# A change to a kernel

A Trainium2 kernel in raw Bass. Each change is traced through the code before it is run; then its result is given, and at the end why.

## The inputs

From the reference program:

~~~python
kernel_name = 'mk_adj_ffn_d1_adj_r2_6c1e4a'
~~~

The reference program's inputs, by name, type and shape:

~~~text
x: float32 [2048, 512]
adj: float32 [2048, 2048]
L0_gnn_W_seq: float32 [512, 512]
L0_gnn_a1: float32 [32]
L0_gnn_a2: float32 [32]
L0_gnn_W_out: float32 [512, 512]
L0_gnn_b_out: float32 [512]
L0_ffn_g1: float32 [512]
L0_ffn_w_qkv: float32 [512, 1536]
L0_ffn_w_o: float32 [512, 512]
L0_ffn_g2: float32 [512]
L0_ffn_w_router: float32 [512, 8]
L0_ffn_w1: float32 [8, 512, 1024]
L0_ffn_w2: float32 [8, 1024, 512]
~~~

## The kernel

This version passes the check below. Parts that the changes do not touch are left out, as marked.

~~~python
from contextlib import ExitStack
import concourse.bass as bass
import numpy as np
from concourse import mybir
F32 = mybir.dt.float32
F32R = mybir.dt.float32r
BF16 = mybir.dt.bfloat16
I32 = mybir.dt.int32
U32 = mybir.dt.uint32
ALU = mybir.AluOpType
ACT = mybir.ActivationFunctionType
AX = mybir.AxisListType.X
ds = bass.ds
P = 128
N, D = 2048, 512
T = N // P
KD = D // P
H, DH = 16, 32
# ... lines 19 to 21 left out
class Stage:
    def __init__(self, nc, name):
        self.nc, self.name, self.ctx = nc, name, ExitStack()
    def __enter__(self):
        self.ctx.__enter__()
        return self
    def __exit__(self, *a):
        return self.ctx.__exit__(*a)
    def sb(self, name, shape, dt=F32):
        return self.ctx.enter_context(self.nc.sbuf_tensor(f"{self.name}_{name}", shape, dt))
    def ps(self, name, shape, dt=F32):
        return self.ctx.enter_context(self.nc.psum_tensor(f"{self.name}_{name}", shape, dt))
class Link:
    def __init__(self, eng, sem):
        self.eng, self.sem, self.n = eng, sem, 0
    def __call__(self, ins):
        self.n += 1
        ins.then_inc(self.sem, 1)
        self.eng.wait_ge(self.sem, self.n)
    def restart(self):
        self.eng.sem_clear(self.sem)
        self.n = 0
def stage_sequence(nc, sem, keep, x, adj, w_seq, a1, a2):
    seq, adjT, s1, s2 = keep["seq"], keep["adjT"], keep["s1"], keep["s2"]
    with Stage(nc, "a") as st:
        X = keep["V"]
# ... lines 48 to 63 left out
        link, sd_ready, ve_ready = sem("a_link"), sem("a_sd_ready"), sem("a_ve_ready")
# ... lines 65 to 71 left out
        ident, ident_b = keep["ident"], keep["ident_b"]
# ... lines 73 to 75 left out
            def _(sp):
                xv = x.rearrange("(t p) d -> p t d", p=P)
                for c in range(4):
                    sp.dma_start(X[:, 4 * c:4 * c + 4, :], xv[:, 4 * c:4 * c + 4, :]).then_inc(x_in[c], 16)
                sp.dma_start(W[:, :, :], w_seq.rearrange("(k p) n -> p k n", p=P)).then_inc(w_in, 16)
                for a, dst in ((a1, arow[0]), (a2, arow[1])):
                    sp.dma_start(dst[:, :], a.partition_broadcast(P)).then_inc(a_in, 16)
                for t in range(T):
                    if t >= 2:
                        sp.wait_ge(adj_cast, t - 1)
                    sp.dma_start(adj_in[t % 2][:, :], adj[t * P:(t + 1) * P, :]).then_inc(adj_loaded[t % 2], 16)
            @block.gpsimd
            def _(pool):
                pool.memset(ident[:, :], 0.0).then_inc(consts, 1)
                pool.memset(ident_b[:, :], 0.0).then_inc(consts, 1)
                pool.wait_ge(consts, 2)
                for m in (ident, ident_b):
                    pool.affine_select(out=m[:, :], in_=m[:, :], compare_op=ALU.not_equal, fill=1.0,
                                       base=0, pattern=[[-1, P]], channel_multiplier=1).then_inc(consts, 1)
# ... lines 95 to 192 left out
def stage_factors(nc, sem, keep, uac_dram):
    s1, s2, ident = keep["s1"], keep["s2"], keep["ident"]
    fB, fD, bias, Dp = (keep[n] for n in ("B", "D", "bias", "Dp"))
    with Stage(nc, "f") as st:
# ... lines 197 to 200 left out
        M = st.sb("M", [P, H])
        sv, rest = st.sb("sv", [P, T, H]), st.sb("rest", [P, T, H])
        m = st.sb("m", [P, H, T])
        uac = st.sb("uac", [P, 3, H, T])
# ... lines 205 to 207 left out
        link, pm_ready, pmT, dg_ready, M_full = (sem("f_" + n) for n in ("link", "pm", "pmT", "dg", "M"))
# ... lines 209 to 241 left out
            def _(act):
                act.wait_ge(sv_ready, 1)
                act.activation(fD[:, :, :], sv[:, :, :], ACT.Exp, scale=ALPHA).then_inc(d_ready, 1)
                act.activation(fB[:, :, :], sv[:, :, :], ACT.Exp)
                act.wait_ge(ac_ready, 1)
                act.activation(uac[:, 1:3, :, :], uac[:, 1:3, :, :], ACT.Exp).then_inc(exp_done, 1)
            @block.tensor
            def _(pe):
                pe.wait_ge(pm_ready, 1)
                pe.transpose(p0[0:H, 0:P], pm[:, :], ident[:, :]).then_inc(pmT, 1)
                pe.wait_ge(link, 1)
                pe.wait_ge(dg_ready, 1)
                pe.matmul(p1[:, 0:H], ones[:, :], dg[:, :], start=True, stop=True).then_inc(M_full, 1)
                flat = uac[:, :, :, :].rearrange("p n h t -> p (n h t)")
                for n in range(6):
                    if n == 0:
                        pe.wait_ge(u_ready, 1)
                    if n == 2:
                        pe.wait_ge(exp_done, 1)
                    mm = pe.transpose(p2[:, n * P:(n + 1) * P], flat[:, n * P:(n + 1) * P], ident[:, :])
                mm.then_inc(turned, 1)
            @block.sync
            def _(sp):
                sp.wait_ge(rows_ready, 2)
                sp.dma_start(uac_dram.rearrange("n h (t q) -> (n h t) q", t=T).rearrange("(c r) q -> r c q", c=6),
                             rows[:, :, :]).then_inc(rows_out, 16)
                sp.wait_ge(rows_out, 16)
SPLITS = 3
TILE = 32
RELUS, MASKS = 2, 3
def stage_masks(nc, sem, keep, uac_dram, near_dram):
# ... lines 273 to 275 left out
    with Stage(nc, "m") as st:
# ... lines 277 to 280 left out
        R = work[:, :].rearrange("p (t c) -> p t c", t=T)
        U, V = st.sb("U", [P, BANK]), work[:, 0:BANK]
        S = [st.sb(f"S{i}", [P, T, SPLITS, C], BF16) for i in range(2)]
        neg = [st.sb(f"neg{i}", [P, T, SPLITS, DH], BF16) for i in range(2)]
# ... lines 285 to 291 stand in the diff
        crow = ub[1]
# ... lines 293 to 295 left out
        setup, link = sem("m_setup"), sem("m_link")
# ... lines 297 to 308 left out
        with nc.Block() as block:
            @block.gpsimd
            def _(pool):
                pool.memset(pick[:, :, :], 1.0).then_inc(setup, 1)
                pool.memset(pick3[:, :], 0.0).then_inc(setup, 1)
                pool.memset(dscale[:, :], 0.0).then_inc(setup, 1)
                for r in range(2):
                    pool.memset(den[r][:, :, :], 0.0).then_inc(setup, 1)
                pool.wait_ge(setup, 5)
                pool.affine_select(out=pick[:, :, :], in_=pick[:, :, :], compare_op=ALU.is_ge, fill=0.0, base=0,
                                   pattern=[[-TILE, 4], [0, TILE]], channel_multiplier=1).then_inc(setup, 1)
                for s in range(SPLITS):
                    pool.affine_select(out=pick3[:, :], in_=pick3[:, :], compare_op=ALU.not_equal, fill=1.0,
                                       base=-H * s, pattern=[[-1, H]], channel_multiplier=1).then_inc(setup, 1)
                    pool.wait_ge(setup, 7 + s)
                pool.affine_select(out=pick[:, :, :], in_=pick[:, :, :], compare_op=ALU.is_ge, fill=0.0, base=5,
                                   pattern=[[TILE, 4], [0, TILE]], channel_multiplier=-1).then_inc(setup, 1)
# ... lines 326 to 371 left out
            def _(act):
                for h in range(H):
                    act.wait_ge(u_in[h % 2], 16 * (h // 2) + 16)
                    for j in range(T):
                        n = h * T + j
                        if n >= RELUS:
                            act.wait_ge(mask_ready, n - RELUS + 1)
                        act.activation(step[n % RELUS][:, :], ub[h % 2][:, :], ACT.Relu, bias=bias[:, j, h:h + 1],
                                       scale=BIG).then_inc(step_ready, 1)
# ... lines 381 to 469 left out
            def _(pe):
# ... lines 471 to 489 left out
                for h in range(H):
# ... lines 491 to 519 left out
                    pe.sem_inc(full[r], 1)
                total(H - 1)
# ... lines 522 to 528 stand in the diff
    outs = lambda a, b: [("out", t) for t in range(a, b)]
    turns = lambda g: [("turn", t) for t in range(4 * g, 4 * g + 4)]
    both = lambda *pairs: [item for pair in pairs for item in pair]
# ... lines 532 to 540 left out
    with Stage(nc, "o") as st:
        Wo, Wq = st.sb("wo", [P, KD, D]), st.sb("wq", [P, KD, 3 * D])
        C, S = st.sb("cos", [P, N]), st.sb("sin", [P, N])
# ... lines 544 to 551 left out
        swap = [st.sb(f"swap{i}", [P, BANK]) for i in range(3)]
# ... lines 553 to 561 stand in the diff
        x_in = [sem(f"o_x_in{i}") for i in range(4)]
# ... lines 563 to 565 left out
        link, full, low_ready, exp_ready, ve_ready, sd_ready, xg_ready, t_full, t_ready = (
            sem("o_" + n) for n in ("link", "full", "low", "exp", "ve", "sd", "xg", "tf", "tr"))
        job_full, evicted, cos_done, rotated, hi_ready, parts_ready = (
            sem("o_" + n) for n in ("jf", "evicted", "cosd", "rotated", "hi", "parts"))
        sent = [sem(f"o_sent{i}") for i in range(2)]
        with nc.Block() as block:
# ... lines 572 to 600 left out
            def _(pool):
                def turn_cos(n):
                    m, g, c = QK[n]
                    pool.wait_ge(evicted, PLACE[("qk", n)] + 1)
                    if n >= 2:
# ... lines 606 to 613 stand in the diff
                    part = Wq[:, :, m * D:(m + 1) * D]
                    pool.tensor_tensor(part, part, gcol[:, :, None].to_broadcast([P, KD, D]), ALU.mult).then_inc(scaled[m], 1)
# ... lines 616 to 626 stand in the diff
                    act.wait_ge(rotated, n + 1)
                    if n >= 2:
                        act.wait_ge(sent[n % 2], 32 * (n // 2))
# ... lines 630 to 773 left out
def stage_attention(nc, sem, keep, parts_dram, o_dram):
    V, ident, ident_b = keep["V"], keep["ident"], keep["ident_b"]
    SCALE = float(DH) ** -0.5
    BIG = -1e30
    QUADS, G = H // 4, 4
# ... lines 779 to 787 left out
        mine = [("piece", p) for p in pieces(c)]
# ... lines 789 to 816 left out
    with Stage(nc, "t") as st:
        Q = st.sb("Q", [P, G, N], F32R)
        K = [st.sb(f"K{r}", [P, G, N], F32R) for r in range(2)]
        E = [st.sb(f"E{i}", [P, G, BANK]) for i in range(3)]
# ... lines 821 to 839 left out
        pv_done, den_done, o_copied, d_copied, entry_full, entry_read, m_ready, mT_ready, setup, link = (
            sem("t_" + n) for n in ("pv", "dend", "o_copied", "d_copied", "ef", "er", "m_ready", "mTr", "setup", "link"))
        o_sent = [sem(f"t_o_sent{i}") for i in range(2)]
        inverted, normed = sem("t_inverted"), sem("t_normed")
        with nc.Block() as block:
# ... lines 845 to 938 left out
            def _(act):
                for n in range(QUADS * NS):
                    q, s = divmod(n, NS)
                    c, kt, off = STEPS[s]
                    for z in range(2):
                        act.wait_ge(s_full[z], n + 1)
                        if n >= 3:
                            act.wait_ge(pv_done, n - 2)
                            act.wait_ge(summed[z], SUMS[(n - 3) // 2 + 1])
                        two = slice(2 * z, 2 * z + 2)
                        act.activation(E[n % 3][:, two, off:BANK], ps_s[:, two, off:BANK], ACT.Exp,
                                       scale=SCALE).then_inc(exp_done[z], 1)
                    if n >= 3 and (n - 3) % NS in END.values():
                        u = (n - 3) // NS * NC + STEPS[(n - 3) % NS][0]
                        denominators_out(act, u)
                denominators_out(act, QUADS * NC - 1)
            @block.vector
            def _(dve):
# ... lines 957 to 964 left out
                PARTS, WIDE = 4, BANK // 4
# ... lines 966 to 1028 left out
            def _(pe):
# ... lines 1030 to 1100 left out
                for q in range(QUADS):
                    for s in range(NS):
# ... lines 1103 to 1119 left out
                            denominators(n // 2 - 1)
# ... lines 1121 to 1127 stand in the diff
        oT = st.sb("oT", [P, KD, N])
# ... lines 1129 to 1138 left out
        o_in = [sem(f"r_o_in{c}") for c in range(NC)]
# ... lines 1140 to 1145 stand in the diff
            def _(sp):
                ov = o_dram.rearrange("(k p) n -> p k n", p=P)
# ... lines 1148 to 1151 left out
                sp.dma_start(W[:, :, :], w_o.rearrange("(k p) n -> p k n", p=P)).then_inc(w_in, 16)
                for c in range(1, NC):
                    load_o(c)
                sp.dma_start(grow[:, :], g2.partition_broadcast(P)).then_inc(g_in, 16)
# ... lines 1156 to 1164 stand in the diff
                    pool.wait_ge(y_ready, t + 1)
                    pool.tensor_tensor(X1[:, t, :], X1[:, t, :], Z[:, t, :], ALU.add).then_inc(res_ready, 1)
# ... lines 1167 to 1214 left out
            def _(dve):
# ... lines 1216 to 1235 left out
                dve.sem_inc(shifted, 1)
                dve.wait_ge(exp_done, 1)
                lk(dve.tensor_reduce(total[:, :, :], lg[:, :, :], AX, ALU.add))
# ... lines 1239 to 1246 stand in the diff
        G, sel, over, tie, tmp, slot = (st.sb(n, [P, T, E]) for n in ("G", "sel", "over", "tie", "tmp", "slot"))
        chosen = [st.sb(f"chosen{c}", [P, T, E]) for c in range(TOP)]
        best, place_of, weight, left = (st.sb(n, [P, T, E]) for n in ("best", "place_of", "weight", "left"))
        top = st.sb("top", [P, T, 1])
        keptb, hit = st.sb("keptb", [P, T, E], BF16), st.sb("hit", [P, T, E], BF16)
        GT, passed, line = st.sb("GT", [P, P]), st.sb("passed", [P, K, P], BF16), st.sb("line", [P, P])
        fold, same = st.sb("fold", [P, E]), st.sb("same", [P, T, E], BF16)
        number, count = st.sb("number", [P, K], I32), st.sb("count", [P, K], BF16)
# ... lines 1255 to 1273 stand in the diff
            @block.gpsimd
            def _(pool):
                for e in range(E):
                    pool.memset(place_of[:, :, e], float(E - e)).then_inc(setup, 1)
                for k in range(K):
# ... lines 1279 to 1300 stand in the diff
                wide = lambda a: a[:, :, :].to_broadcast([P, T, E])
                for c, value in enumerate((prob, left)):
# ... lines 1303 to 1307 left out
                    if c == 0:
                        lk(dve.scalar_tensor_tensor(left[:, :, :], chosen[0][:, :, :], -2.0, prob[:, :, :], ALU.mult, ALU.add))
# ... lines 1310 to 1315 stand in the diff
                lk(dve.tensor_copy(GT[:, :], ps_g[:, 0:P]))
                for n, bit in enumerate(BITS):
# ... lines 1318 to 1323 stand in the diff
                    dve.wait_ge(added, n + 1)
                    lk(dve.tensor_scalar(more[:, :], ps_c[:, 0:K], CAP - 0.5, None, ALU.is_gt))
                    with nc.allow_low_precision(reason="a count of at most three"):
                        lk(dve.tensor_reduce(steps[:, :], more[:, :], AX, ALU.add))
# ... lines 1328 to 1334 stand in the diff
                cut = ps_l[:, 0:P].rearrange("p (t e) -> p t e", e=E)
# ... lines 1336 to 1345 left out
                dve.wait_ge(placed, 1)
                lk(dve.tensor_tensor(tmp[:, :, :], ps_p[:, 0:T * E].rearrange("p (t e) -> p t e", e=E),
                                     room[:, None, :].to_broadcast([P, T, E]), ALU.is_lt))
                lk(dve.tensor_tensor(tie[:, :, :], tie[:, :, :], tmp[:, :, :], ALU.mult))
# ... lines 1350 to 1373 stand in the diff
                for n in range(len(BITS)):
                    pe.wait_ge(passed_ready, K * (n + 1))
                    pe.matmul(ps_c[:, 0:K], flat(same), count[:, :], start=True, stop=True).then_inc(added, 1)
# ... lines 1377 to 1380 left out
                for n in range(2):
                    pe.wait_ge(kept_ready, n + 1)
                    pe.matmul(ps_p[:, 0:T * E], before[:, :], flat(keptb), start=True, stop=False)
                    for t in range(T - 1):
                        mm = pe.matmul(ps_p[:, (t + 1) * E:T * E].rearrange("p (t e) -> p t e", e=E), onesb[:, :],
# ... lines 1386 to 1396 stand in the diff
        w2s = [st.sb(f"w2{n}", [P, FK, D], F32R) for n in ("h", "l")]
        xe = st.sb("xe", [P, ST, D])
# ... lines 1399 to 1408 stand in the diff
        h_full, h_high, h_ready = sem("e_hf"), sem("e_hh"), sem("e_hr")
        y_full, y_ready = sem("e_yf"), sem("e_yr")
        y_sent = [sem(f"e_ys{i}") for i in range(2)]
# ... lines 1412 to 1416 left out
        with nc.Block() as block:
            @block.sync
            def _(sp):
                def load(e, first=False):
                    if not first:
# ... lines 1422 to 1430 stand in the diff
                for e in range(1, EXPERTS):
# ... lines 1432 to 1442 stand in the diff
                    (w2r, w2s, w2c, w2_in, w2_used, w2_high, w2_ready))
# ... lines 1444 to 1453 left out
            def _(act):
# ... lines 1455 to 1463 left out
                def hidden(e):
                    for n in range(HN):
# ... lines 1466 to 1469 left out
                        act.activation(hT[0][:, f, half * HC:(half + 1) * HC], ps_h[n % 4][:, 0:HC], ACT.Relu).then_inc(h_high, 1)
                for e in range(EXPERTS):
                    inputs(e)
# ... lines 1473 to 1478 stand in the diff
                    dve.tensor_tensor(xT[1][:, :, s * P:(s + 1) * P],
                                      ps_t[s % 2][:, :].rearrange("p (k q) -> p k q", q=P), cut.bitcast(F32),
                                      ALU.subtract).then_inc(x_ready, 1)
                def hidden(e):
                    for n in range(HN):
# ... lines 1484 to 1488 left out
                        dve.scalar_tensor_tensor(hT[1][:, f, cut], ps_h[n % 4][:, 0:HC], 0.0,
                                                 hT[0][:, f, cut].bitcast(F32), ALU.max, ALU.subtract).then_inc(h_ready, 1)
                def output(e, s):
                    dve.wait_ge(y_full, e * ST + s + 1)
# ... lines 1493 to 1509 stand in the diff
            @block.tensor
# ... lines 1511 to 1519 stand in the diff
                        mm = pe.transpose(ps_t[s % 2][:, k * P:(k + 1) * P], xe[:, s, k * P:(k + 1) * P], ident[:, :])
                    mm.then_inc(x_full, 1)
                def hidden(e):
                    for n in range(HN):
                        f, half = n // 2, n % 2
# ... lines 1525 to 1530 stand in the diff
                            pe.wait_ge(h_ready, e * HN)
# ... lines 1532 to 1541 left out
                def outputs(e):
                    pe.wait_ge(h_ready, e * HN + HN)
                    pe.wait_ge(w2_ready, e * 4 + 4)
                    for s in range(ST):
# ... lines 1546 to 1550 left out
                        for f in range(FK):
                            for wp, hp in PARTS:
                                mm = pe.matmul(ps_y[s % 2][:, :], hT[hp][:, f, s * P:(s + 1) * P], w2s[wp][:, f, :],
# ... lines 1554 to 1610 stand in the diff
    cos = np.repeat(np.cos(angle).astype(np.float32).T, 2, axis=0)
    sin = np.repeat(np.sin(angle).astype(np.float32).T, 2, axis=0)
    sin[0::2] *= np.float32(-1.0)
    return {"cos": np.tile(cos, (4, 1)), "sin": np.tile(sin, (4, 1))}
def program(nc, ins, outs, scratch, upto=99):
    sems = {}
    ctx = ExitStack()
    with ctx:
        def sem(name):
            if name not in sems:
                sems[name] = nc.alloc_semaphore(name=name)
            return sems[name]
# ... lines 1623 to 1625 left out
            nc.all_engine_barrier()
# ... lines 1627 to 1634 stand in the diff
                keep["hT"] = rows[:, :].rearrange("p (t k q) -> p t k q", t=T, k=KD)
                with Stage(nc, "gat") as gat:
# ... lines 1637 to 1641 left out
                    with Stage(nc, "s12") as early:
                        keep["s1"], keep["s2"] = early.sb("s1", [P, T, H]), early.sb("s2", [P, T, H])
                        stage_sequence(nc, sem, keep, ins["x"], ins["adj"], ins["L0_gnn_W_seq"], ins["L0_gnn_a1"],
                                       ins["L0_gnn_a2"])
# ... lines 1646 to 1665 stand in the diff
# ... lines 1666 to 1670 left out
    ins = {n: nc.dram_tensor(f"in_{n}", a.shape, mybir.dt.from_np(a.dtype), kind="ExternalInput").ap()
           for n, a in arrays.items()}
    out = nc.dram_tensor("out", (N, D), F32, kind="ExternalOutput").ap()
    scratch = {n: nc.dram_tensor(f"scratch_{n}", shape, dt).ap() for n, (shape, dt) in SCRATCH.items()}
# ... lines 1675 to 1677 left out
~~~

## The check

Each version is built for the chip and then run in the instruction-level simulator with its race detector on. The run must end, and the outputs must be finite and agree with the reference within bounds. A version can fail by a data race, a semaphore race, a deadlock, NaN or inf, wrong values, a read of memory that it has not written, or a refusal by the build. The simulator fills memory that was never written with NaN and refuses most reads of bytes that still belong to an earlier tile.

## Change 1, to the kernel above

~~~diff
--- before.py
+++ after.py
@@ -285,7 +285,8 @@
         den = [st.sb(f"den{i}", [P, T, TILE], BF16) for i in range(2)]
         scale, dscale, near = st.sb("scale", [P, 2, BANK]), st.sb("dscale", [P, BANK]), st.sb("near", [P, BANK])
         dsum = st.sb("dsum", [P, BANK])
-        pick, pick3 = st.sb("pick", [P, 4, TILE]), st.sb("pick3", [SPLITS * H, H])
+        pick = keep["pick"]
+        pick3 = st.sb("pick3", [SPLITS * H, H])
         rec = dsum
         idle = S[1][0:SPLITS * H, :, :, :].rearrange("p t s c -> p (t s c)")
         gd = [idle[:, 2 * BANK * i:2 * BANK * (i + 1)].bitcast(F32) for i in range(2)]
@@ -522,7 +523,7 @@
 EXPERTS, FFN, TOP, CAP = 8, 1024, 2, 640
 ROWS = 3 * DH
 NC = N // BANK
-def stage_front(nc, sem, keep, x, w_out, b_out, g1, w_qkv, cos, sin, parts_dram, xe_dram):
+def stage_front(nc, sem, keep, x, w_out, b_out, g1, w_qkv, cos, sin, parts_dram):
     hT, V, X1, mv, inv, ident = (keep[n] for n in ("hT", "V", "X1", "mv", "inv", "ident"))
     BANKS = 4
     QK = [(m, g, c) for c in range(NC) for m in range(2) for g in range(KD)]
@@ -553,9 +554,6 @@
         spun = [st.sb(f"spun{i}", [P, BANK]) for i in range(2)]
         hi = [st.sb(f"hi{i}", [P, BANK], F32R) for i in range(2)]
         lo = [st.sb(f"lo{i}", [P, BANK], F32R) for i in range(2)]
-        zeros = st.sb("zeros", [P, 4 * D])
-        zeroed, cleared = sem("o_zeroed"), sem("o_cleared")
-        CLEARS = EXPERTS * CAP // (4 * P)
         ps_s = [st.ps(f"s{i}", [P, BANK]) for i in range(2)]
         ps_t = [st.ps(f"t{i}", [P, BANK]) for i in range(2)]
         ps = [st.ps(f"p{i}", [P, BANK]) for i in range(BANKS)]
@@ -606,8 +604,6 @@
                         pool.wait_ge(rotated, n - 1)
                     pool.tensor_tensor(spun[n % 2][:, :], raw[n % 2][:, :], C[:, c * BANK:(c + 1) * BANK],
                                        ALU.mult).then_inc(cos_done, 1)
-                pool.memset(zeros[:, :], 0.0).then_inc(zeroed, 1)
-                pool.wait_ge(zeroed, 1)
                 pool.wait_ge(g_in, 16 * KD)
                 for m in (2, 0, 1):
                     pool.wait_ge(wq_in[m], 16)
@@ -616,11 +612,6 @@
                 pool.wait_ge(cs_in, 32)
                 for n in range(len(QK)):
                     turn_cos(n)
-                    r = n - 18
-                    if 0 <= r < CLEARS:
-                        pool.dma_start(xe_dram[r * 4 * P:(r + 1) * 4 * P, :].rearrange("(p r) d -> p (r d)", r=4),
-                                       zeros[:, :]).then_inc(cleared, 16)
-                pool.wait_ge(cleared, 16 * CLEARS)
             @block.scalar
             def _(act):
                 def high(n):
@@ -1121,7 +1112,7 @@
                         values(n)
                     own, coming = coming, 0
                 denominators(QUADS * NS // 2 - 1)
-def stage_router(nc, sem, keep, w_o, g2, w_router, o_dram, res_dram):
+def stage_router(nc, sem, keep, w_o, g2, w_router, o_dram, z_dram, out):
     X1, Z, mv, rstd, prob, ident = (keep[n] for n in ("X1", "Z", "mv", "rstd", "prob", "ident"))
     with Stage(nc, "r") as st:
         W, Wr = st.sb("w", [P, KD, D]), st.sb("wr", [P, KD, EXPERTS])
@@ -1140,6 +1131,7 @@
         g_in, wr_in = sem("r_g_in"), sem("r_wr_in")
         w_in, link, full, y_ready, ms_ready, ve_ready, sd_ready, z_ready, zT_full, zT_ready = (
             sem("r_" + n) for n in ("w_in", "link", "full", "y", "ms", "ve", "sd", "z", "zTf", "zTr"))
+        z_out = sem("r_z_out")
         lg_full, res_ready, res_out, shifted, exp_done = (sem("r_" + n) for n in ("lg", "res", "res_out", "shift", "exp"))
         with nc.Block() as block:
             @block.sync
@@ -1156,9 +1148,14 @@
                 sp.dma_start(Wr[:, :, :], w_router.rearrange("(k p) n -> p k n", p=P)).then_inc(wr_in, 16)
                 for c in range(4):
                     sp.wait_ge(res_ready, 4 * c + 4)
-                    sp.dma_start(res_dram.rearrange("(t p) d -> p t d", p=P)[:, 4 * c:4 * c + 4, :],
+                    sp.dma_start(out.rearrange("(t p) d -> p t d", p=P)[:, 4 * c:4 * c + 4, :],
                                  X1[:, 4 * c:4 * c + 4, :]).then_inc(res_out, 16)
+                for c in range(4):
+                    sp.wait_ge(z_ready, 4 * c + 4)
+                    sp.dma_start(z_dram.rearrange("(t p) d -> p t d", p=P)[:, 4 * c:4 * c + 4, :],
+                                 Z[:, 4 * c:4 * c + 4, :]).then_inc(z_out, 16)
                 sp.wait_ge(res_out, 64)
+                sp.wait_ge(z_out, 64)
             @block.gpsimd
             def _(pool):
                 for t in range(T):
@@ -1239,8 +1236,8 @@
                 lk(dve.reciprocal(total[:, :, :], total[:, :, :]))
                 lk(dve.tensor_tensor(prob[:, :, :], lg[:, :, :], total[:, :, :].to_broadcast([P, T, EXPERTS]), ALU.mult))
 FAR = 1 << 20
-def stage_slots(nc, sem, keep, xe_dram):
-    Z, prob, gate, place = (keep[n] for n in ("Z", "prob", "gate", "place"))
+def stage_slots(nc, sem, keep):
+    prob, marks, column, tile = (keep[n] for n in ("prob", "marks", "column", "tile"))
     E, K = EXPERTS, 3
     ident = keep["ident"]
     with Stage(nc, "s") as st:
@@ -1255,19 +1252,17 @@
         thr, base, cand = st.sb("thr", [P, 1], I32), st.sb("base", [P, K], I32), st.sb("cand", [P, K], I32)
         more, steps = st.sb("more", [P, K], I32), st.sb("steps", [P, 1], I32)
         room = st.sb("room", [P, E])
-        first = st.sb("first", [P, E])
         onesb, before = st.sb("onesb", [P, P], BF16), st.sb("before", [P, P], BF16)
-        choice = st.sb("choice", [P, T, E])
-        kept = st.sb("kept", [P, T])
-        dest = st.sb("dest", [P, T])
-        index = st.sb("index", [P, 2, T], U32)
+        tok, toki = st.sb("tok", [P, T, 1]), st.sb("toki", [P, T], I32)
+        sloti, parti = st.sb("sloti", [P, E, T], I32), st.sb("parti", [P, 2, E, T], I32)
+        rest = st.sb("rest", [P, E, T])
         ps_c = st.ps("c", [P, BANK])
         ps_p = st.ps("p", [P, BANK])
         ps_g, ps_l = st.ps("g", [P, BANK]), st.ps("l", [P, BANK])
         G_ready, G_turned, same_ready, passed_ready, added, line_ready, line_turned = (
             sem("s_" + n) for n in ("G", "GT", "same", "passed", "added", "line", "lineT"))
-        setup, link, hit_ready, counted, kept_ready, placed, index_ready, scattered = (
-            sem("s_" + n) for n in ("setup", "link", "hit", "counted", "kept", "placed", "index", "scattered"))
+        setup, link, hit_ready, counted, kept_ready, placed, numbered = (
+            sem("s_" + n) for n in ("setup", "link", "hit", "counted", "kept", "placed", "numbered"))
         BITS = list(range(28, -1, -2))
         flat = lambda a: a[:, :, :].rearrange("p t e -> p (t e)")
         with nc.Block() as block:
@@ -1279,22 +1274,17 @@
                     pool.memset(number[:, k:k + 1], k + 1).then_inc(setup, 1)
                 pool.memset(onesb[:, :], 1.0).then_inc(setup, 1)
                 pool.memset(before[:, :], 1.0).then_inc(setup, 1)
-                for e in range(E):
-                    pool.memset(first[:, e:e + 1], float(e * CAP)).then_inc(setup, 1)
-                pool.wait_ge(setup, 2 + 2 * E + K)
+                pool.iota(toki[:, :], pattern=[[P, T]], base=0, channel_multiplier=1).then_inc(setup, 1)
+                pool.wait_ge(setup, 3 + E + K)
                 pool.affine_select(out=before[:, :], in_=before[:, :], compare_op=ALU.is_gt, fill=0.0,
                                    base=0, pattern=[[1, P]], channel_multiplier=-1).then_inc(setup, 1)
-                for c in range(TOP):
-                    pool.wait_ge(index_ready, c + 1)
-                    for t in range(T):
-                        pool.indirect_dma_start(out=xe_dram, out_offset=bass.IndirectOffsetOnAxis(ap=index[:, c, t:t + 1], axis=0),
-                                                in_=Z[:, t, :], in_offset=None, bounds_check=E * CAP - 1,
-                                                oob_is_err=False).then_inc(scattered, 16)
-                pool.wait_ge(scattered, 16 * TOP * T)
+                for t in range(T):
+                    pool.memset(marks[:, :, t, 1], float(t)).then_inc(numbered, 1)
+                pool.wait_ge(numbered, T)
             @block.vector
             def _(dve):
                 lk = Link(dve, link)
-                dve.wait_ge(setup, 3 + 2 * E + K)
+                dve.wait_ge(setup, 4 + E + K)
                 lk(dve.tensor_reduce(fold[:, :], ident[:, :].rearrange("p (t e) -> p e t", e=E), AX, ALU.add))
                 lk(dve.tensor_copy(same[:, :, :], fold[:, None, :].to_broadcast([P, T, E])))
                 dve.sem_inc(same_ready, 1)
@@ -1310,6 +1300,8 @@
                 lk(dve.tensor_tensor(sel[:, :, :], chosen[0][:, :, :], chosen[1][:, :, :], ALU.add))
                 lk(dve.tensor_tensor(G[:, :, :], prob[:, :, :], sel[:, :, :], ALU.mult))
                 dve.sem_inc(G_ready, 1)
+                lk(dve.tensor_copy(tok[:, :, 0], toki[:, :]))
+                lk(dve.tensor_copy(marks[:, :, :, 0], toki[:, 0:1, None].to_broadcast([P, E, T])))
                 lk(dve.memset(thr[:, :], 0))
                 dve.tensor_scalar(cand[:, :], number[:, :], BITS[0], None, ALU.logical_shift_left)
                 dve.wait_ge(G_turned, 1)
@@ -1318,6 +1310,9 @@
                     for k in range(K):
                         dve.tensor_scalar(passed[:, k, :], GT[:, :], cand[:, k:k + 1].bitcast(F32), None, ALU.is_ge, ALU.add,
                                           accum_out=count[:, k:k + 1]).then_inc(passed_ready, 1)
+                    if n:
+                        lk(dve.scalar_tensor_tensor(thr[:, :], steps[:, :], BITS[n - 1], thr[:, :],
+                                                    ALU.logical_shift_left, ALU.bitwise_or))
                     if n + 1 < len(BITS):
                         lk(dve.scalar_tensor_tensor(base[:, :], number[:, :], BITS[n + 1], thr[:, :].to_broadcast([P, K]),
                                                     ALU.logical_shift_left, ALU.bitwise_or))
@@ -1328,7 +1323,7 @@
                     if n + 1 < len(BITS):
                         lk(dve.scalar_tensor_tensor(cand[:, :], steps[:, :].to_broadcast([P, K]), bit, base[:, :],
                                                     ALU.logical_shift_left, ALU.bitwise_or))
-                    lk(dve.scalar_tensor_tensor(thr[:, :], steps[:, :], bit, thr[:, :], ALU.logical_shift_left, ALU.bitwise_or))
+                lk(dve.scalar_tensor_tensor(thr[:, :], steps[:, :], BITS[-1], thr[:, :], ALU.logical_shift_left, ALU.bitwise_or))
                 lk(dve.tensor_copy(line[:, :], thr[:, :].bitcast(F32).to_broadcast([P, P])))
                 dve.sem_inc(line_ready, 1)
                 dve.wait_ge(line_turned, 1)
@@ -1350,24 +1345,30 @@
                 lk(dve.tensor_tensor(over[:, :, :], over[:, :, :], tie[:, :, :], ALU.add))
                 lk(dve.tensor_copy(keptb[:, :, :], over[:, :, :]))
                 dve.sem_inc(kept_ready, 1)
+                dve.wait_ge(counted, 2)
+                lk(dve.tensor_reduce(room[:, :], ps_c[:, 0:T * E].rearrange("p (t e) -> p e t", e=E), AX, ALU.add))
+                lk(dve.tensor_tensor(tmp[:, :, :], tok[:, :, :].to_broadcast([P, T, E]),
+                                     room[:, None, :].to_broadcast([P, T, E]), ALU.add))
                 dve.wait_ge(placed, 2)
-                lk(dve.tensor_tensor(slot[:, :, :], ps_p[:, 0:T * E].rearrange("p (t e) -> p t e", e=E),
-                                     first[:, None, :].to_broadcast([P, T, E]), ALU.add))
-                for c in range(TOP):
-                    lk(dve.tensor_tensor(choice[:, :, :], chosen[c][:, :, :], over[:, :, :], ALU.mult))
-                    lk(dve.tensor_reduce(kept[:, :], choice[:, :, :], AX, ALU.add))
-                    lk(dve.tensor_tensor(tmp[:, :, :], choice[:, :, :], prob[:, :, :], ALU.mult))
-                    lk(dve.tensor_reduce(gate[:, c, :], tmp[:, :, :], AX, ALU.add))
-                    lk(dve.tensor_tensor(tmp[:, :, :], choice[:, :, :], slot[:, :, :], ALU.mult))
-                    lk(dve.tensor_reduce(dest[:, :], tmp[:, :, :], AX, ALU.add))
-                    dve.tensor_copy(place[:, c, :], dest[:, :])
-                    lk(dve.tensor_scalar(kept[:, :], kept[:, :], -float(FAR), float(FAR), ALU.mult, ALU.add))
-                    lk(dve.tensor_tensor(dest[:, :], dest[:, :], kept[:, :], ALU.add))
-                    lk(dve.tensor_copy(index[:, c, :], dest[:, :]))
-                    dve.sem_inc(index_ready, 1)
+                behind = ps_p[:, 0:T * E].rearrange("p (t e) -> p t e", e=E)
+                lk(dve.tensor_tensor(tmp[:, :, :], tmp[:, :, :], behind, ALU.subtract))
+                lk(dve.tensor_tensor(slot[:, :, :], behind, tmp[:, :, :], ALU.subtract))
+                lk(dve.tensor_tensor(slot[:, :, :], slot[:, :, :], over[:, :, :], ALU.mult))
+                lk(dve.tensor_tensor(slot[:, :, :], slot[:, :, :], tmp[:, :, :], ALU.add))
+                lk(dve.tensor_copy(sloti[:, :, :], slot[:, :, :].rearrange("p t e -> p e t")))
+                lk(dve.tensor_scalar(parti[:, 0, :, :], sloti[:, :, :], P - 1, None, ALU.bitwise_and))
+                lk(dve.tensor_scalar(parti[:, 1, :, :], sloti[:, :, :], 7, None, ALU.logical_shift_right))
+                dve.tensor_copy(column[:, :, :], parti[:, 0, :, :])
+                dve.tensor_copy(tile[:, :, :], parti[:, 1, :, :])
+                lk(dve.tensor_tensor(rest[:, :, :], prob[:, :, :].rearrange("p t e -> p e t"),
+                                     over[:, :, :].rearrange("p t e -> p e t"), ALU.mult))
+                for n in range(2, 5):
+                    lk(dve.tensor_copy(marks[:, :, :, n], rest[:, :, :]))
+                    if n < 4:
+                        lk(dve.tensor_tensor(rest[:, :, :], rest[:, :, :], marks[:, :, :, n], ALU.subtract))
             @block.tensor
             def _(pe):
-                pe.wait_ge(setup, 3 + 2 * E + K)
+                pe.wait_ge(setup, 4 + E + K)
                 pe.wait_ge(G_ready, 1)
                 pe.transpose(ps_g[:, 0:P], flat(G), ident[:, :]).then_inc(G_turned, 1)
                 pe.wait_ge(same_ready, 1)
@@ -1386,11 +1387,14 @@
                                        keptb[:, t:t + 1, :].to_broadcast([P, T - 1 - t, E]),
                                        start=False, stop=(t == T - 2))
                     mm.then_inc(placed, 1)
+                    if n == 1:
+                        pe.matmul(ps_c[:, 0:T * E], onesb[:, :], flat(keptb), start=True, stop=True).then_inc(counted, 1)
 FK = FFN // P
 ST = CAP // P
 HC = CAP // 2
-def stage_experts(nc, sem, keep, w1, w2, xe_dram, ye_dram):
-    ident = keep["ident"]
+def stage_experts(nc, sem, keep, w1, w2, z_dram, out):
+    ident, marks, column, tile = (keep[n] for n in ("ident", "marks", "column", "tile"))
+    MARKS = 5
     with Stage(nc, "e") as st:
         w1r, w2r = st.sb("w1r", [P, KD, FFN]), st.sb("w2r", [P, FK, D])
         w1s = [st.sb(f"w1{n}", [P, KD, FFN], F32R) for n in ("h", "l")]
@@ -1399,10 +1403,19 @@
         xT = [st.sb(f"xT{n}", [P, KD, CAP], F32R) for n in ("h", "l")]
         hT = [st.sb(f"hT{n}", [P, FK, CAP], F32R) for n in ("h", "l")]
         ye = [st.sb(f"ye{i}", [P, D]) for i in range(2)]
+        counti, countb = st.sb("counti", [P, P], I32), st.sb("countb", [P, P], BF16)
+        spot, mine = st.sb("spot", [P, T, P], BF16), st.sb("mine", [P, T, ST], BF16)
+        moved = st.sb("moved", [P, T, ST, MARKS], BF16)
+        line = st.sb("line", [P, ST, MARKS])
+        token = [st.sb(f"token{i}", [P, ST], U32) for i in range(3)]
+        gate = [st.sb(f"gate{i}", [P, ST]) for i in range(3)]
         ps_h = [st.ps(f"h{i}", [P, BANK]) for i in range(4)]
         ps_t = [st.ps(f"t{i}", [P, BANK]) for i in range(2)]
         ps_y = [st.ps(f"y{i}", [P, BANK]) for i in range(2)]
-        w1_in, w2_in, xe_in = sem("e_w1_in"), sem("e_w2_in"), sem("e_xe_in")
+        listed = ps_h[3][:, HC:HC + ST * MARKS]
+        w1_in, w2_in, marked, list_full, list_ready = (sem("e_" + n) for n in ("w1_in", "w2_in", "marked", "listf", "listr"))
+        counted, link = sem("e_counted"), sem("e_link")
+        xe_in = [sem(f"e_xe_in{i}") for i in range(ST)]
         w1_high, w1_ready, w2_high, w2_ready = (sem("e_" + n) for n in ("w1h", "w1r", "w2h", "w2r"))
         w1_used, w2_used = sem("e_w1_used"), sem("e_w2_used")
         x_full, x_high, x_ready = sem("e_xf"), sem("e_xh"), sem("e_xr")
@@ -1422,9 +1435,6 @@
                         sp.wait_ge(w1_ready, e * 4)
                     sp.dma_start(w1r[:, :, :], w1[ds(e, 1), :, :].rearrange("e (k p) f -> p (e k) f", p=P)).then_inc(w1_in, 16)
                     if not first:
-                        sp.wait_ge(x_full, e * ST)
-                    sp.dma_start(xe[:, :, :], xe_dram[ds(e * CAP, CAP), :].rearrange("(s p) d -> p s d", p=P)).then_inc(xe_in, 16)
-                    if not first:
                         sp.wait_ge(w2_ready, e * 4)
                     sp.dma_start(w2r[:, :, :], w2[ds(e, 1), :, :].rearrange("e (f p) d -> p (e f) d", p=P)).then_inc(w2_in, 16)
                 load(0, first=True)
@@ -1432,11 +1442,31 @@
                     load(e)
             @block.gpsimd
             def _(pool):
+                def gather(e):
+                    pool.wait_ge(list_ready, e + 1)
+                    if e:
+                        pool.wait_ge(x_full, e * ST)
+                    for s in range(ST):
+                        pool.indirect_dma_start(out=xe[:, s, :], out_offset=None, in_=z_dram,
+                                                in_offset=bass.IndirectOffsetOnAxis(ap=token[e % 3][:, s:s + 1], axis=0),
+                                                bounds_check=N - 1, oob_is_err=True).then_inc(xe_in[s], 16)
+                def add_rows(e, s):
+                    if s == 0 and e:
+                        pool.wait_ge(y_sent[0], 48 * e)
+                        pool.wait_ge(y_sent[1], 32 * e)
+                    pool.wait_ge(y_ready, e * ST + s + 1)
+                    pool.indirect_dma_start(out=out, out_offset=bass.IndirectOffsetOnAxis(ap=token[e % 3][:, s:s + 1], axis=0),
+                                            in_=ye[s % 2][:, :], in_offset=None, bounds_check=N - 1, oob_is_err=True,
+                                            compute_op=ALU.add).then_inc(y_sent[s % 2], 16)
+                pool.iota(counti[:, :], pattern=[[1, P]], base=0, channel_multiplier=0).then_inc(counted, 1)
+                gather(0)
                 for e in range(EXPERTS):
+                    if e + 1 < EXPERTS:
+                        gather(e + 1)
                     for s in range(ST):
-                        pool.wait_ge(y_ready, e * ST + s + 1)
-                        pool.dma_start(ye_dram[ds(e * CAP + s * P, P), :], ye[s % 2][:, :]).then_inc(y_sent[s % 2], 16)
-                        pool.wait_ge(y_sent[s % 2], e * (16 * (3 if s % 2 == 0 else 2)) + 16 * (s // 2 + 1))
+                        add_rows(e, s)
+                pool.wait_ge(y_sent[0], 48 * EXPERTS)
+                pool.wait_ge(y_sent[1], 32 * EXPERTS)
             def split_plan(eng, which, e, n, high):
                 raw, parts, cut, arrived, used, hs, rs = (
                     (w1r, w1s, w1c, w1_in, w1_used, w1_high, w1_ready) if which == 1 else
@@ -1473,6 +1503,26 @@
                     hidden(e)
             @block.vector
             def _(dve):
+                lk = Link(dve, link)
+                def mark(e):
+                    if e:
+                        dve.wait_ge(list_full, e)
+                    dve.tensor_tensor(spot[:, :, :], countb[:, None, :].to_broadcast([P, T, P]),
+                                      column[:, e, :, None].to_broadcast([P, T, P]), ALU.is_equal).then_inc(marked, 1)
+                    lk(dve.tensor_tensor(mine[:, :, :], countb[:, None, 0:ST].to_broadcast([P, T, ST]),
+                                         tile[:, e, :, None].to_broadcast([P, T, ST]), ALU.is_equal))
+                    for n in range(MARKS):
+                        dve.tensor_tensor(moved[:, :, :, n], mine[:, :, :],
+                                          marks[:, e, :, n:n + 1].to_broadcast([P, T, ST]), ALU.mult).then_inc(marked, 1)
+                def take_list(e):
+                    dve.wait_ge(list_full, e + 1)
+                    if e >= 3:
+                        dve.wait_ge(y_sent[0], 48 * (e - 2))
+                        dve.wait_ge(y_sent[1], 32 * (e - 2))
+                    lk(dve.tensor_copy(line[:, :, :], listed.rearrange("p (s n) -> p s n", s=ST)))
+                    dve.scalar_tensor_tensor(token[e % 3][:, :], line[:, :, 1], float(P), line[:, :, 0], ALU.mult, ALU.add).then_inc(list_ready, 1)
+                    lk(dve.tensor_tensor(gate[e % 3][:, :], line[:, :, 2], line[:, :, 3], ALU.add))
+                    lk(dve.tensor_tensor(gate[e % 3][:, :], gate[e % 3][:, :], line[:, :, 4], ALU.add))
                 def tokens(e, s):
                     dve.wait_ge(x_high, e * ST + s + 1)
                     cut = xT[0][:, :, s * P:(s + 1) * P]
@@ -1493,17 +1543,28 @@
                     sent = e * (16 * (3 if s % 2 == 0 else 2)) + 16 * (s // 2)
                     if sent:
                         dve.wait_ge(y_sent[s % 2], sent)
-                    dve.tensor_copy(ye[s % 2][:, :], ps_y[s % 2][:, :]).then_inc(y_ready, 1)
+                    dve.tensor_scalar(ye[s % 2][:, :], ps_y[s % 2][:, :], gate[e % 3][:, s:s + 1], None,
+                                      ALU.mult).then_inc(y_ready, 1)
+                dve.wait_ge(counted, 1)
+                lk(dve.tensor_copy(countb[:, :], counti[:, :]))
+                mark(0)
+                take_list(0)
+                mark(1)
                 for s in range(ST):
                     if s < 4:
                         split_plan(dve, 1, 0, s, False)
                     tokens(0, s)
+                take_list(1)
                 for e in range(EXPERTS):
                     hidden(e)
                     for s in range(ST):
                         if e + 1 < EXPERTS and s < 4:
                             split_plan(dve, 1, e + 1, s, False)
                         output(e, s)
+                        if s == 0 and e + 2 < EXPERTS:
+                            mark(e + 2)
+                        if s == 3 and e + 2 < EXPERTS:
+                            take_list(e + 2)
                         if e + 1 < EXPERTS:
                             for n in BEHIND[s]:
                                 tokens(e + 1, n)
@@ -1511,9 +1572,16 @@
             def _(pe):
                 pe.sem_inc(w1_used, 1)
                 pe.sem_inc(w2_used, 1)
+                def make_list(e):
+                    pe.wait_ge(marked, (1 + MARKS) * (e + 1))
+                    if e:
+                        pe.wait_ge(list_ready, e)
+                    for t in range(T):
+                        mm = pe.matmul(listed, spot[:, t, :], moved[:, t, :, :].rearrange("p s n -> p (s n)"),
+                                       start=(t == 0), stop=(t == T - 1))
+                    mm.then_inc(list_full, 1)
                 def turn(e, s):
-                    if s == 0:
-                        pe.wait_ge(xe_in, e * 16 + 16)
+                    pe.wait_ge(xe_in[s], e * 16 + 16)
                     if e * ST + s >= 2:
                         pe.wait_ge(x_ready, e * ST + s - 1 if s >= 2 else e * ST)
                     for k in range(KD):
@@ -1525,6 +1593,8 @@
                         if n == 0:
                             pe.wait_ge(x_ready, e * ST + ST)
                             pe.wait_ge(w1_ready, e * 4 + 4)
+                        if n == 3:
+                            pe.wait_ge(list_ready, min(e + 2, EXPERTS))
                         if n >= 4:
                             pe.wait_ge(h_ready, e * HN + n - 3)
                         elif e:
@@ -1554,57 +1624,20 @@
                                                start=(m == 0), stop=(m == 3 * FK - 1))
                                 m += 1
                         mm.then_inc(y_full, 1)
+                        if s == 2 and e + 2 < EXPERTS:
+                            make_list(e + 2)
                         if e + 1 < EXPERTS:
                             for n in BEHIND[s]:
                                 turn(e + 1, n)
                     pe.wait_ge(y_full, e * ST + ST)
                     pe.sem_inc(w2_used, 1)
+                make_list(0)
+                make_list(1)
                 for s in range(ST):
                     turn(0, s)
                 for e in range(EXPERTS):
                     hidden(e)
                     outputs(e)
-def stage_combine(nc, sem, keep, res_dram, ye_dram, out):
-    gate, place = keep["gate"], keep["place"]
-    R = 4
-    with Stage(nc, "c") as st:
-        base = st.sb("base", [P, T, D])
-        part = [[st.sb(f"part{i}{c}", [P, D]) for c in range(TOP)] for i in range(R)]
-        base_in = [sem(f"c_base_in{i}") for i in range(4)]
-        got = [sem(f"c_got{i}") for i in range(R)]
-        link, used, done, sent = (sem("c_" + n) for n in ("link", "used", "done", "sent"))
-        rv = res_dram.rearrange("(t p) d -> p t d", p=P)
-        ov = out.rearrange("(t p) d -> p t d", p=P)
-        with nc.Block() as block:
-            @block.sync
-            def _(sp):
-                for c in range(4):
-                    sp.dma_start(base[:, 4 * c:4 * c + 4, :], rv[:, 4 * c:4 * c + 4, :]).then_inc(base_in[c], 16)
-                for t in range(0, T, 2):
-                    sp.wait_ge(done, t + 2)
-                    sp.dma_start(ov[:, t:t + 2, :], base[:, t:t + 2, :]).then_inc(sent, 16)
-                sp.wait_ge(sent, 16 * T // 2)
-            @block.gpsimd
-            def _(pool):
-                for t in range(T):
-                    if t >= R:
-                        pool.wait_ge(used, t - R + 1)
-                    for c in range(TOP):
-                        pool.indirect_dma_start(out=part[t % R][c][:, :], out_offset=None, in_=ye_dram,
-                                                in_offset=bass.IndirectOffsetOnAxis(ap=place[:, c, t:t + 1], axis=0),
-                                                bounds_check=EXPERTS * CAP - 1, oob_is_err=False).then_inc(got[t % R], 16)
-            @block.vector
-            def _(dve):
-                lk = Link(dve, link)
-                for t in range(T):
-                    if t % 4 == 0:
-                        dve.wait_ge(base_in[t // 4], 16)
-                    dve.wait_ge(got[t % R], 32 * (t // R + 1))
-                    for c in range(TOP):
-                        lk(dve.scalar_tensor_tensor(base[:, t, :], part[t % R][c][:, :], gate[:, c, t:t + 1],
-                                                    base[:, t, :], ALU.mult, ALU.add))
-                    dve.sem_inc(used, 1)
-                    dve.sem_inc(done, 1)
 def constants():
     theta = (10000.0 ** (-2.0 * (np.arange(DH // 2) / DH))).astype(np.float32)
     angle = np.arange(N, dtype=np.float32)[:, None] * theta[None, :]
@@ -1627,8 +1660,10 @@
         keep = {"consts_ready": sem("consts_ready")}
         with Stage(nc, "all") as whole:
             keep["ident"], keep["ident_b"] = whole.sb("ident", [P, P]), whole.sb("ident_b", [P, P], BF16)
-            keep["prob"] = whole.sb("prob", [P, T, EXPERTS])
-            keep["gate"], keep["place"] = whole.sb("gate", [P, TOP, T]), whole.sb("place", [P, TOP, T], U32)
+            space = whole.sb("marks", [P, EXPERTS * T * 5], BF16)
+            keep["marks"] = space[:, :].rearrange("p (e t n) -> p e t n", e=EXPERTS, t=T)
+            keep["pick"] = space[:, 0:8 * 32].bitcast(F32).rearrange("p (c d) -> p c d", c=4)
+            keep["column"], keep["tile"] = (whole.sb(n, [P, EXPERTS, T], BF16) for n in ("column", "tile"))
             with Stage(nc, "k") as k:
                 rows = k.sb("rows", [P, T * D])
                 keep["V"] = keep["Z"] = rows[:, :].rearrange("p (t d) -> p t d", t=T)
@@ -1646,20 +1681,18 @@
                         stage_factors(nc, sem, keep, scratch["uac"])
                     stage_masks(nc, sem, keep, scratch["uac"], scratch["near"])
                 recycle()
-                keep["X1"] = k.sb("X1", [P, T, D])
+                keep["X1"], keep["prob"] = k.sb("X1", [P, T, D]), k.sb("prob", [P, T, EXPERTS])
                 keep["mv"], keep["inv"] = k.sb("mv", [P, T, 2]), k.sb("inv", [P, 2, T])
                 keep["rstd"] = keep["inv"][:, 0, :]
                 stage_front(nc, sem, keep, ins["x"], ins["L0_gnn_W_out"], ins["L0_gnn_b_out"], ins["L0_ffn_g1"],
-                            ins["L0_ffn_w_qkv"], ins["cos"], ins["sin"], scratch["parts"], scratch["xe"])
+                            ins["L0_ffn_w_qkv"], ins["cos"], ins["sin"], scratch["parts"])
                 stage_attention(nc, sem, keep, scratch["parts"], scratch["o"])
                 recycle()
                 stage_router(nc, sem, keep, ins["L0_ffn_w_o"], ins["L0_ffn_g2"], ins["L0_ffn_w_router"],
-                             scratch["o"], scratch["res"])
-                stage_slots(nc, sem, keep, scratch["xe"])
-            stage_experts(nc, sem, keep, ins["L0_ffn_w1"], ins["L0_ffn_w2"], scratch["xe"], scratch["ye"])
-            stage_combine(nc, sem, keep, scratch["res"], scratch["ye"], outs[0])
-SCRATCH = {"uac": ((3, H, N), F32), "near": ((H, N), F32), "parts": ((4, D, N), F32), "o": ((D, N), F32), "res": ((N, D), F32),
-           "xe": ((EXPERTS * CAP, D), F32), "ye": ((EXPERTS * CAP, D), F32)}
+                             scratch["o"], scratch["z"], outs[0])
+                stage_slots(nc, sem, keep)
+            stage_experts(nc, sem, keep, ins["L0_ffn_w1"], ins["L0_ffn_w2"], scratch["z"], outs[0])
+SCRATCH = {"uac": ((3, H, N), F32), "near": ((H, N), F32), "parts": ((4, D, N), F32), "o": ((D, N), F32), "z": ((N, D), F32)}
 NAMES = ["x", "adj", "L0_gnn_W_seq", "L0_gnn_a1", "L0_gnn_a2", "L0_gnn_W_out", "L0_gnn_b_out", "L0_ffn_g1",
          "L0_ffn_w_qkv", "L0_ffn_w_o", "L0_ffn_g2", "L0_ffn_w_router", "L0_ffn_w1", "L0_ffn_w2"]
 def kernel(**inputs):
~~~

### Trace

1. Hunks in order.
   - Masks: `pick` becomes `keep["pick"]`.
   - Front: `xe_dram`, `zeros` and the clearing DMAs go.
   - Router: stores X1 to `out` and Z to `z_dram`, with new semaphore `r_z_out`.
   - Slots: `toki` iota, `tok`, a delayed `thr` update, slot arithmetic, and `marks`, `column`, `tile`; scatters go.
   - Experts: per-expert lists made by matmul into `ps_h[3][:, 320:345]`, row gathers into `xe`, gated `ye`, accumulating scatters into `out`.
   - Combine stage goes.
   - Program: `marks` space, `prob` moved into `k`, new scratch `z`.

2. Does `pick` fit its alias? `space[:, 0:8 * 32].bitcast(F32)` is 256 bf16, or 512 bytes, which is 128 fp32 = 4 x 32. The masks stage memsets all of it before use, and `marks` is written only in slots, a later block. `prob` now lives in `k`: router and slots run inside `k`, and the experts do not name it. Closed.

3. Front waits: `zeroed` and `cleared` go with both their increments and their waits. No printed line still reads `xe_dram` or `zeros`.

4. Router: `sp.wait_ge(z_ready, 4 * c + 4)`. The increments of `z_ready` are left out, so one per tile is not visible. The four stores give `z_out` 64, which the stage waits for, as with `res_out`. X1 is stored after `res_ready` reaches 4, 8, 12, 16, as before. So `z` and `out` have both landed before the experts.

5. Slots setup counts: E memsets of `place_of`, K of `number`, two of `onesb` and `before`, one iota: 3+E+K, which Pool waits for. The affine select makes 4+E+K, the value DVE and PE wait for. Closed.

6. Is the `thr` search still right? At n=0, `thr` is 0 and `base` is number<<26. After `steps`, `cand` is steps<<28 | base. At n=1, `thr` takes steps<<28 before `steps` is overwritten, then `base` uses BITS[2]. At n=14 `thr` takes the step of n=13, and the line after the loop adds BITS[-1]. Every step is taken once.

7. Slot arithmetic. `tok` is 128t+p, `room` the kept total of the expert, `behind` the kept tokens ahead. A token not kept gets room + tok - behind, which is the kept total plus its rank among the unkept; a kept one gets `behind`. This is a permutation of 0..2047, so each expert's first 640 slots name 640 different tokens. Each subtraction has one PSUM input. `counted` reaches 2 only by the new matmul if the left-out earlier group adds one. That matmul overwrites `ps_c` after `kept_ready` 2, when the bit-search reads have passed.

8. Gate: `rest` is `prob * over`, while the old code used `chosen[c] * over`. Could `over` be one for a token that did not choose the expert? If an expert has under 640 choosers, `thr` stays 0 and every unchosen G of 0 equals it; `tie` would then have to be masked by `sel`. The lines that form `over` and `tie` (1336 to 1345) are left out. If unmasked, unchosen tokens would get a real gate and the values would be wrong. This stays open, as no printed line decides it.

9. Exactness: marks 0 and 1 are p and t, under 128, exact in bf16. Marks 2 to 4 are three successive bf16 pieces of the gate, with `lk` between. DVE writes n=0 and 2..4, Pool writes n=1 at all 16 t; the bytes are disjoint and all five are written for every e and t. `column` is at most 127 and `tile` at most 15, exact.

10. List matmul: lhsT `spot[:, t, :]` is [128,128], rhs is [128,25], with start at t=0 and stop at t=15. Output partition is slot & 127, column group slot >> 7; tiles 5 and up match no count. Each output has one nonzero term. `token` is t*128+p, at most 2047, inside `bounds_check=N - 1`.

11. PSUM bank of `ps_h[3]`: 320+25 = 345, under 512. Per the Trainium skill's PSUM page, a start clears the written bits of the whole bank, and two engines must not touch one bank and quadrant at once. `make_list(e+2)` runs after `pe.wait_ge(h_ready, e * HN + HN)`, so the hidden groups in that bank are closed and DVE has read them; DVE's op reads `hT[0]`, so ACT's half precedes. The next PE write there is hidden(e+1), n==3, which waits `list_ready` e+3, and that increment comes from an op after the `lk` copy out of PSUM. For e=0 the wait is 2; for e=6 and 7 it is 8. Closed.

12. Start-up: DVE mark(0) makes `marked` 6; PE list 0; take_list(0); mark(1) makes 12; PE list 1 waits `list_ready` 1. Pool gather(0) follows `list_ready` 1; turns 0..4 wait their own `xe_in[s]`. DVE does tokens(0, 0..4), then take_list(1), which lets hidden(0) pass n==3. Pool's gather(1) waits `list_ready` 2 and `x_full` 5, both met. No cycle.

13. Middle, e=3: DVE marks list 5 after output(3,0), waiting `list_full` 5, met. PE makes it after s==2 with `marked` 36 and `list_ready` 5. DVE takes it at s==3, waiting `y_sent` 144 and 96: the adds of experts 0..2. Pool issues those after `y_ready` 15 and gather(3), neither needing list 5. The token slot 5%3=2 last served expert 2, now sent. The last list, 7, is taken at e=5; gather(7) runs in Pool's trip 6. No cycle.

14. Accumulation. The DMA page warns that an accumulating DMA must not meet another access of the same bytes, and that repeated rows lose additions. Step 7 makes rows unique within an expert, and `add_rows(e, 0)` waits 48e and 32e, so experts do not overlap. Adds of one expert go to disjoint rows.

15. One semaphore with two DMAs in flight? add(e,2) waits `y_ready` 5e+3, and DVE's output(e,2) waited `y_sent[0]` 48e+16, so add(e,0) is complete. For s=3 the value is 32e+16. Only one is in flight per semaphore. `xe_in[s]` holds one DMA per expert, the next after `x_full`. Closed.

16. Space in the experts: printed tiles are 174080 bytes; the new ones add about 6.0 KB, and the "all" tiles 2560, about 182.7 KB of roughly 213 KB, so a margin remains over the printed tiles.

17. Weighing: semaphores, bank sharing and list arithmetic close on printed lines. The riskiest new access is the accumulating scatter into `out`, closed by `pool.wait_ge(y_sent[0], 48 * e)` and the permutation of step 7. The remaining doubt is whether `over` excludes unchosen tokens (step 8), which would show as wrong values. The forecast is a pass.

Verdict before the run: it passes the check (chance of passing: 70 in 100).

### Result

The version passed the check. It also gave the right result on a Trainium2 chip.

## Why change 1 passed

A near version failed with a data race:

~~~text
PsumBankConflict: PSUM bank conflict (core 0): PE WRITE(e_h3) and the earlier DVE READ(e_h3) both use PSUM bank 3, partitions 0-31, and nothing orders them: the earlier instruction is DVE instruction #2091 and engine PE is only synchronized with DVE instructions through #2090.
Prior Instruction I-25526 : DVE TensorCopy wait:S[e_listf]>=2 out=[dt.float32@e_line_set:[[25, 128], [1, 25]]] in=[dt.float32@e_h3_set+320:[[512, 128], [1, 25]]]  update:S[e_link]++1
[cut]
~~~

From that version to this one:

~~~diff
--- before.py
+++ after.py
@@ -1594,4 +1594,6 @@
                             pe.wait_ge(x_ready, e * ST + ST)
                             pe.wait_ge(w1_ready, e * 4 + 4)
+                        if n == 3:
+                            pe.wait_ge(list_ready, min(e + 2, EXPERTS))
                         if n >= 4:
                             pe.wait_ge(h_ready, e * HN + n - 3)
~~~

The easiest place to break was PSUM bank `ps_h[3]`, which now serves twice: hidden matmuls write columns 0 to 319, and `listed = ps_h[3][:, HC:HC + ST * MARKS]` takes 320 to 344. Disjoint columns do not help. The PSUM skill page says TensorE and VectorE must not touch one bank and quadrant at once, and the message applies that rule to bank 3.

What keeps it right is `pe.wait_ge(list_ready, min(e + 2, EXPERTS))` at `n == 3`, the matmul that reuses the bank. `list_ready` is raised by the `token` op, which follows the `lk` copy out of `listed`, so the read has finished.

The near version lacked only that wait. Its message names the DVE TensorCopy waiting `S[e_listf]>=2`, the copy in `take_list(1)`, against a PE write to `e_h3`. On DVE, `take_list(1)` follows `tokens(0, 4)`. PE entered `hidden(0)` on `x_ready` 5, which likely is the #2090 sync, one instruction short of the copy #2091. At e = 0, n = 3 the printed lines give no other wait. Whether later experts were also exposed depends on `BEHIND`, which is not printed. The near version on a chip: not run. This version passed there.

The trace in hindsight. Step 11 decided it: it named the shared bank, the rule and the `list_ready` wait, with 2 for e = 0 and 8 for e = 6 and 7, all of which recount. Step 17 ranked the accumulating scatter as the riskiest access; the near run shows the bank reuse was at least as exposed. The byte sum (174080, about 6.0 KB, 2560), the semaphore values and the start-up order recount. Steps 4, 7, 8 and 11 leaned on left-out lines: the `z_ready` increments, the first `counted`, the forming of `over`, the ACT order. The pass settles these for the tested inputs; in step 8 `over` likely excludes unchosen tokens.

To carry over. When a change puts a second result in spare columns of a PSUM bank, check that the next TensorE write anywhere in that bank waits for the VectorE read of the new columns, in the first round as well as the steady one.
